# Attention prologue: splitting the next tile's heads inside the current row maximum, deferring some query stacks into the next tile's row maximum, and interleaving the projection products

A Trainium2 kernel in raw Bass, reviewed for correctness before it was run.

## The reference

~~~python
import numpy as np
import jax
import jax.numpy as jnp
def _softmax(x, axis=-1):
    return jax.nn.softmax(x, axis=axis)
def _gelu(x):
    return jax.nn.gelu(x, approximate=True)
def _silu(x):
    return jax.nn.silu(x)
def _sigmoid(x):
    return jax.nn.sigmoid(x)
def _layernorm(x, axis=-1, eps=1e-05):
    m = jnp.mean(x, axis=axis, keepdims=True)
    v = jnp.var(x, axis=axis, keepdims=True)
    return (x - m) / jnp.sqrt(v + eps)
def _scatter_add(tgt, idx, src, axis=0):
    return tgt.at[idx].add(src)
def _segment_sum(src, seg, n):
    return jax.ops.segment_sum(src, seg, n)
kernel_name = 'mk_adaln_d1_jaxref_r4_22f9aa'
def setup_inputs(seed: int=0):
    np.random.seed(seed)
    _w = jnp.asarray
    def _L0_attn_setup():
        import jax, jax.numpy as jnp
        import numpy as np
        EPS = 1e-06
        ROPE_BASE = 10000.0
        def rmsnorm(x, w):
            return x * jax.lax.rsqrt(jnp.mean(x * x, axis=-1, keepdims=True) + EPS) * w
        def apply_rope(x, seq_axis_len):
            hd = x.shape[-1]
            inv_freq = 1.0 / ROPE_BASE ** (jnp.arange(0, hd, 2, dtype=jnp.float32) / hd)
            ang = jnp.arange(seq_axis_len, dtype=jnp.float32)[:, None] * inv_freq[None, :]
            cos = jnp.concatenate([jnp.cos(ang), jnp.cos(ang)], axis=-1)
            sin = jnp.concatenate([jnp.sin(ang), jnp.sin(ang)], axis=-1)
            x1, x2 = (x[..., :hd // 2], x[..., hd // 2:])
            rot = jnp.concatenate([-x2, x1], axis=-1)
            return x * cos + rot * sin
        key = jax.random.key(seed)
        ks = jax.random.split(key, 9)
        B, S, D, H = (2, 512, 512, 16)
        hd = D // H
        s = 0.02
        return {'x': jax.random.normal(ks[0], (B, S, D), dtype=jnp.float32), 'Wq': jax.random.normal(ks[1], (D, D), dtype=jnp.float32) * s, 'Wk': jax.random.normal(ks[2], (hd, D), dtype=jnp.float32) * s, 'Wv': jax.random.normal(ks[3], (hd, D), dtype=jnp.float32) * s, 'Wo': jax.random.normal(ks[4], (D, D), dtype=jnp.float32) * s, 'w_pre': jnp.ones((D,), dtype=jnp.float32), 'w_qn': jnp.ones((hd,), dtype=jnp.float32), 'w_kn': jnp.ones((hd,), dtype=jnp.float32)}
    _L0_attn_in = _L0_attn_setup()
    def _L0_ffn_setup():
        import jax, jax.numpy as jnp
        import numpy as np
        from jax import lax
        E = 64
        H = 512
        I = 176
        G = 8
        TOPK_GROUP = 4
        K = 8
        B, S = (2, 512)
        N = B * S
        CAP = 2 * N * K // E
        SCALE = 2.5
        def _route(x, router_weight, e_bias):
            logits = x.astype(jnp.float32) @ router_weight.astype(jnp.float32).T
            scores = jax.nn.sigmoid(logits)
            sc = scores + e_bias
            n = x.shape[0]
            group_scores = lax.top_k(sc.reshape(n, G, E // G), 2)[0].sum(-1)
            grp_idx = lax.top_k(group_scores, TOPK_GROUP)[1]
            group_mask = jnp.zeros((n, G), jnp.float32).at[jnp.arange(n)[:, None], grp_idx].set(1.0)
            score_mask = jnp.repeat(group_mask, E // G, axis=1)
            masked = jnp.where(score_mask > 0, sc, 0.0)
            topk_idx = lax.top_k(masked, K)[1]
            topk_w = jnp.take_along_axis(scores, topk_idx, axis=1)
            topk_w = topk_w / (topk_w.sum(-1, keepdims=True) + 1e-20)
            return (topk_idx, topk_w * SCALE)
        def _moe_experts(x, topk_idx, topk_w, w_gate, w_up, w_down):
            n = x.shape[0]
            flat_e = topk_idx.reshape(-1)
            rows = jnp.repeat(jnp.arange(n), K)
            oh = jax.nn.one_hot(flat_e, E, dtype=jnp.int32)
            pos = jnp.cumsum(oh, axis=0) - oh
            pos = jnp.take_along_axis(pos, flat_e[:, None], axis=1)[:, 0]
            valid = (pos < CAP).astype(x.dtype)
            p = jnp.minimum(pos, CAP - 1)
            buf = jnp.zeros((E, CAP, H), x.dtype).at[flat_e, p].add(x[rows] * valid[:, None])
            g = jnp.einsum('ech,ehi->eci', buf, w_gate)
            u = jnp.einsum('ech,ehi->eci', buf, w_up)
            y = jnp.einsum('eci,eih->ech', jax.nn.silu(g) * u, w_down)
            y_tok = y[flat_e, p] * (topk_w.reshape(-1) * valid)[:, None]
            return jnp.zeros((n, H), x.dtype).at[rows].add(y_tok)
        def _shared_mlp(x, sh_gate, sh_up, sh_down):
            return jax.nn.silu(x @ sh_gate) * (x @ sh_up) @ sh_down
        key = jax.random.key(seed)
        ks = jax.random.split(key, 9)
        f32 = jnp.float32
        return {'hidden_states': jax.random.normal(ks[0], (B, S, H), f32), 'router_weight': jax.random.normal(ks[1], (E, H), f32) * (2.0 / H) ** 0.5, 'e_bias': jnp.zeros((E,), f32), 'w_gate': jax.random.normal(ks[2], (E, H, I), f32) * (1.0 / H) ** 0.5, 'w_up': jax.random.normal(ks[3], (E, H, I), f32) * (1.0 / H) ** 0.5, 'w_down': jax.random.normal(ks[4], (E, I, H), f32) * (1.0 / I) ** 0.5, 'sh_gate': jax.random.normal(ks[5], (H, I), f32) * (1.0 / H) ** 0.5, 'sh_up': jax.random.normal(ks[6], (H, I), f32) * (1.0 / H) ** 0.5, 'sh_down': jax.random.normal(ks[7], (I, H), f32) * (1.0 / I) ** 0.5}
    _L0_ffn_in = _L0_ffn_setup()
    _L0_c = _w((lambda *s: np.random.randn(*s).astype(np.float32) * 0.05)(2, 512))
    _L0_wmod = _w((lambda *s: np.random.randn(*s).astype(np.float32) * 0.05)(512, 6 * 512) * 512 ** (-0.5))
    _d = {'L0_attn_x': _L0_attn_in['x'], 'L0_attn_Wq': _L0_attn_in['Wq'], 'L0_attn_Wk': _L0_attn_in['Wk'], 'L0_attn_Wv': _L0_attn_in['Wv'], 'L0_attn_Wo': _L0_attn_in['Wo'], 'L0_attn_w_pre': _L0_attn_in['w_pre'], 'L0_attn_w_qn': _L0_attn_in['w_qn'], 'L0_attn_w_kn': _L0_attn_in['w_kn'], 'L0_ffn_router_weight': _L0_ffn_in['router_weight'], 'L0_ffn_e_bias': _L0_ffn_in['e_bias'], 'L0_ffn_w_gate': _L0_ffn_in['w_gate'], 'L0_ffn_w_up': _L0_ffn_in['w_up'], 'L0_ffn_w_down': _L0_ffn_in['w_down'], 'L0_ffn_sh_gate': _L0_ffn_in['sh_gate'], 'L0_ffn_sh_up': _L0_ffn_in['sh_up'], 'L0_ffn_sh_down': _L0_ffn_in['sh_down'], 'L0_c': _L0_c, 'L0_wmod': _L0_wmod}
    _x0 = _d['L0_attn_x']
    _d['L0_attn_x'] = jax.random.normal(jax.random.fold_in(jax.random.key(seed), 1), (2, 1024, 512), dtype=_x0.dtype)
    del _x0
    return _d
def reference(L0_attn_x, L0_attn_Wq, L0_attn_Wk, L0_attn_Wv, L0_attn_Wo, L0_attn_w_pre, L0_attn_w_qn, L0_attn_w_kn, L0_ffn_router_weight, L0_ffn_e_bias, L0_ffn_w_gate, L0_ffn_w_up, L0_ffn_w_down, L0_ffn_sh_gate, L0_ffn_sh_up, L0_ffn_sh_down, L0_c, L0_wmod):
    def _L0_attn_ref(x, Wq, Wk, Wv, Wo, w_pre, w_qn, w_kn):
        import jax, jax.numpy as jnp
        import numpy as np
        EPS = 1e-06
        ROPE_BASE = 10000.0
        def rmsnorm(x, w):
            return x * jax.lax.rsqrt(jnp.mean(x * x, axis=-1, keepdims=True) + EPS) * w
        def apply_rope(x, seq_axis_len):
            hd = x.shape[-1]
            inv_freq = 1.0 / ROPE_BASE ** (jnp.arange(0, hd, 2, dtype=jnp.float32) / hd)
            ang = jnp.arange(seq_axis_len, dtype=jnp.float32)[:, None] * inv_freq[None, :]
            cos = jnp.concatenate([jnp.cos(ang), jnp.cos(ang)], axis=-1)
            sin = jnp.concatenate([jnp.sin(ang), jnp.sin(ang)], axis=-1)
            x1, x2 = (x[..., :hd // 2], x[..., hd // 2:])
            rot = jnp.concatenate([-x2, x1], axis=-1)
            return x * cos + rot * sin
        B, S, D = x.shape
        H = 16
        hd = D // H
        scale = hd ** (-0.5)
        q = (x @ Wq.T).reshape(B, S, H, hd).transpose(0, 2, 1, 3)
        k = x @ Wk.T
        v = x @ Wv.T
        q = apply_rope(q, S)
        k = apply_rope(k, S)
        q = rmsnorm(q, w_qn)
        k = rmsnorm(k, w_kn)
        scores = jnp.einsum('bhqd,bkd->bhqk', q, k) * scale
        causal = jnp.tril(jnp.ones((S, S), dtype=bool))
        scores = jnp.where(causal, scores, jnp.finfo(scores.dtype).min)
        attn = jax.nn.softmax(scores, axis=-1)
        out = jnp.einsum('bhqk,bkd->bhqd', attn, v)
        out = out.transpose(0, 2, 1, 3).reshape(B, S, D)
        out = rmsnorm(out, w_pre)
        return out @ Wo.T
    def _L0_ffn_ref(hidden_states, router_weight, e_bias, w_gate, w_up, w_down, sh_gate, sh_up, sh_down):
        import jax, jax.numpy as jnp
        import numpy as np
        from jax import lax
        E = 64
        H = 512
        I = 176
        G = 8
        TOPK_GROUP = 4
        K = 8
        B, S = (2, 512)
        N = B * S
        CAP = 2 * N * K // E
        SCALE = 2.5
        def _route(x, router_weight, e_bias):
            logits = x.astype(jnp.float32) @ router_weight.astype(jnp.float32).T
            scores = jax.nn.sigmoid(logits)
            sc = scores + e_bias
            n = x.shape[0]
            group_scores = lax.top_k(sc.reshape(n, G, E // G), 2)[0].sum(-1)
            grp_idx = lax.top_k(group_scores, TOPK_GROUP)[1]
            group_mask = jnp.zeros((n, G), jnp.float32).at[jnp.arange(n)[:, None], grp_idx].set(1.0)
            score_mask = jnp.repeat(group_mask, E // G, axis=1)
            masked = jnp.where(score_mask > 0, sc, 0.0)
            topk_idx = lax.top_k(masked, K)[1]
            topk_w = jnp.take_along_axis(scores, topk_idx, axis=1)
            topk_w = topk_w / (topk_w.sum(-1, keepdims=True) + 1e-20)
            return (topk_idx, topk_w * SCALE)
        def _moe_experts(x, topk_idx, topk_w, w_gate, w_up, w_down):
            n = x.shape[0]
            flat_e = topk_idx.reshape(-1)
            rows = jnp.repeat(jnp.arange(n), K)
            oh = jax.nn.one_hot(flat_e, E, dtype=jnp.int32)
            pos = jnp.cumsum(oh, axis=0) - oh
            pos = jnp.take_along_axis(pos, flat_e[:, None], axis=1)[:, 0]
            valid = (pos < CAP).astype(x.dtype)
            p = jnp.minimum(pos, CAP - 1)
            buf = jnp.zeros((E, CAP, H), x.dtype).at[flat_e, p].add(x[rows] * valid[:, None])
            g = jnp.einsum('ech,ehi->eci', buf, w_gate)
            u = jnp.einsum('ech,ehi->eci', buf, w_up)
            y = jnp.einsum('eci,eih->ech', jax.nn.silu(g) * u, w_down)
            y_tok = y[flat_e, p] * (topk_w.reshape(-1) * valid)[:, None]
            return jnp.zeros((n, H), x.dtype).at[rows].add(y_tok)
        def _shared_mlp(x, sh_gate, sh_up, sh_down):
            return jax.nn.silu(x @ sh_gate) * (x @ sh_up) @ sh_down
        orig_shape = hidden_states.shape
        x = hidden_states.reshape(-1, H)
        topk_idx, topk_w = _route(x, router_weight, e_bias)
        moe_out = _moe_experts(x, topk_idx, topk_w.astype(x.dtype), w_gate, w_up, w_down)
        out = moe_out + _shared_mlp(x, sh_gate, sh_up, sh_down)
        return out.reshape(orig_shape)
    x = L0_attn_x
    mod = (_silu(L0_c) @ L0_wmod).reshape(L0_c.shape[0], 6, 1, -1)
    sa, ca, ga, sb, cb, gb = (mod[:, 0], mod[:, 1], mod[:, 2], mod[:, 3], mod[:, 4], mod[:, 5])
    ga = (2 * (ga >= 0) - 1) * jnp.maximum(jnp.abs(ga), 0.25)
    gb = (2 * (gb >= 0) - 1) * jnp.maximum(jnp.abs(gb), 0.25)
    h = _layernorm(x, axis=-1) * (1 + ca) + sa
    x = x + ga * _L0_attn_ref(h, L0_attn_Wq, L0_attn_Wk, L0_attn_Wv, L0_attn_Wo, L0_attn_w_pre, L0_attn_w_qn, L0_attn_w_kn)
    h = _layernorm(x, axis=-1) * (1 + cb) + sb
    x = x + gb * _L0_ffn_ref(h, L0_ffn_router_weight, L0_ffn_e_bias, L0_ffn_w_gate, L0_ffn_w_up, L0_ffn_w_down, L0_ffn_sh_gate, L0_ffn_sh_up, L0_ffn_sh_down)
    return x
_drawn_inputs = setup_inputs
def setup_inputs(seed=0):
    import zlib
    import numpy as np
    out = dict(_drawn_inputs(seed))
    spreads = {'L0_attn_w_pre': (1.0, 0.2),
     'L0_attn_w_qn': (1.0, 0.2),
     'L0_attn_w_kn': (1.0, 0.555),
     'L0_ffn_e_bias': (0.0, 0.1)}
    factors = {}
    for name, (base, spread) in spreads.items():
        noise = np.random.default_rng([zlib.crc32(name.encode()), seed]).standard_normal(out[name].shape)
        drawn = base * np.exp(spread * noise) if base else spread * noise
        out[name] = jnp.asarray(drawn.astype(out[name].dtype))
    for name, factor in factors.items():
        out[name] = (out[name] * factor).astype(out[name].dtype)
    return out
~~~

## The kernel before

This version passed the check below.

Parts that the change does not touch are left out, as marked.

~~~python
import concourse.bass as bass
from concourse import mybir
from contextlib import ExitStack
B, S, D = 2, 1024, 512
H, HD = 16, 32
P = 128
NTOK = B * S
TPB = S // P
NT = NTOK // P
CH = 512
TPC = CH // P
QC = S // CH
KC = D // P
GH = 4
NG = H // GH
E, EI, TOPK, GROUPS, TOPG = 64, 176, 8, 8, 4
CAP = 2 * 1024 * TOPK // E
HALVES = CAP // P
NSLOT = E * CAP
ROUTED_SCALE = 2.5
LN_EPS, RMS_EPS = 1e-5, 1e-6
EXTRA = CAP
IA = 112
IB = EI - IA
NSH = NTOK // CAP
UNITS_B = sum(NG * 2 * TPC * (qc + 1) for qc in range(QC))
PVS_B = UNITS_B // 2
C_ID = 0
C_COS = P
C_SIN = C_COS + TPB * HD
C_EROW = C_SIN + TPB * HD
C_TRI = C_EROW + E
C_TRASH = C_TRI + GROUPS * GROUPS
NCONST = C_TRASH + TPB * TOPK
def build_program(nc, x, c_t, wmod, wq_t, wkv_t, wo_t, w_pre, w_qn, w_kn, router_t, e_bias,
                  gate_up, w_down, sh_gate_up, sh_down, consts, masks, tokids, slot_init, out):
    f32, f32r, bf16, i32 = mybir.dt.float32, mybir.dt.float32r, mybir.dt.bfloat16, mybir.dt.int32
    ALU, ACT, AX = mybir.AluOpType, mybir.ActivationFunctionType, mybir.AxisListType
    ds = bass.ds
    h2_dram = nc.dram_tensor("h2_dram", [NTOK + EXTRA, D + E], f32).ap()
    acc_dram = nc.dram_tensor("acc_dram", [NTOK + EXTRA, D], f32).ap()
    rows_dram = nc.dram_tensor("rows_dram", [B, 4 * D], f32).ap()
    slot_dram = nc.dram_tensor("slot_dram", [NSLOT + TPB * TOPK * P, 1], i32).ap()
    ctx = ExitStack()
    with ctx:
        def sem(name):
            return ctx.enter_context(nc.semaphore(name))
        def sb(where, name, shape, dt=f32):
            return where.enter_context(nc.sbuf_tensor(name, shape, dt))
# ... lines 50 to 96 left out
        RG = TPB * GROUPS
# ... lines 98 to 181 left out
        ps = ctx.enter_context(nc.psum_tensor("ps", [P, 8, 512], f32))
# ... lines 183 to 215 left out
        (s_var, s_rstd, s_xn, s_xT, s_hT, s_q, s_qk, s_square, s_rope, s_ms, s_rr, s_parts, s_pack, s_packT, s_mm,
         s_max, s_nmax, s_st, s_qT) = (sem("s_" + n) for n in (
             "var", "rstd", "xn", "xT", "hT", "q", "qk", "square", "rope", "ms", "rr", "parts", "pack", "packT", "mm",
             "max", "nmax", "st", "qT"))
        s_sc, s_exp, s_mask, s_pv, s_on, s_sq = (sem("s_" + n) for n in ("sc", "exp", "mask", "pv", "on", "sq"))
        (s_oss, s_oms, s_orstd, s_at, s_atd, s_var2, s_rstd2, s_h2, s_h2t, s_h2T, s_lg, s_ex, s_sel, s_pos,
         s_pay) = (sem("s_" + n) for n in (
             "oss", "oms", "orstd", "at", "atd", "var2", "rstd2", "h2", "h2t", "h2T", "lg", "ex", "sel", "pos",
             "pay"))
        s_T, s_xa, s_xd, s_gu, s_act, s_hidden, s_hh, s_hid, s_dn, s_ya, s_yd = (sem("s_e" + n) for n in (
            "T", "xa", "xd", "gu", "act", "hidden", "hh", "hid", "dn", "ya", "yd"))
        s_guh, s_gul, s_dh, s_dl, s_dp, s_shh, s_shl = (sem("s_" + n) for n in (
            "guh", "gul", "dh", "dl", "dp", "shh", "shl"))
        s_from, s_to, s_fin = sem("s_from"), sem("s_to"), sem("s_fin")
        s_ot = sem("s_ot")
        s_yfree = sem("s_yfree")
        s_step = sem("s_step")
        def hold(eng, semaphore, value):
            eng.wait_ge(semaphore, value)
            eng.sem_inc(s_step, 1)
        def xtile(t):
            return xres[:, ds(t, 1), :].rearrange("p a n -> p (a n)")
        def rows(b, tile):
            return tile[:, ds(b, 1), :].rearrange("p a n -> p (a n)")
        BESIDE = (TPC, TPC + 1)
        KEYS = NG * TPC
        MAXES = [sum(2 * H if j in BESIDE else H for j in range(i)) for i in range(TPB + 1)]
        def unit_of(b, qc, g, kt, pr):
            return b * UNITS_B + qc * (NG * 2 * TPC) + g * (2 * TPC * (qc + 1)) + (2 * kt + pr)
        def stack_bank(i, q4):
            return 7 - q4 % 2 if i in BESIDE else 5 + 2 * (q4 % 2)
        def beside(i, slot):
            return (i - TPC) * (H // 2) + slot // 2
        AT_PROJECT, AT_TURN, AT_LOGITS = 1, 5, 7
        OUT_BANKS = (4, 6, 2, 3)
        STORED = (TPC + TPC // 2, TPC // 2)
        SLOTTED = 16 * TPB * TOPK
        block = ctx.enter_context(nc.Block())
        @block.sync
        def _(sp):
            sp.dma_start(ct_s[:, :, :], c_t).then_inc(s_mod_in, 16)
            wv = wmod.rearrange("(c p) n -> p c n", p=P)
            xv = x.rearrange("(t p) n -> p t n", p=P)
            sp.dma_start(wmod_s[:, :, 0:2 * D], wv[:, :, 0:2 * D]).then_inc(s_mod_in, 16)
            for c in range(4):
                sp.dma_start(xres[:, 4 * c:4 * c + 4, :], xv[:, 4 * c:4 * c + 4, :]).then_inc(s_x, 16)
            for k in range(2):
                cols = slice((2 + 2 * k) * D, (4 + 2 * k) * D)
                sp.dma_start(wmod_s[:, :, cols], wv[:, :, cols]).then_inc(s_rows_in[k], 16)
            sp.dma_start(slot_dram[0:NSLOT, :].rearrange("(p s) c -> p (s c)", p=P), slot_init).then_inc(s_slot_init, 16)
            sp.wait_ge(s_rows, 1)
            sp.dma_start(rows_dram, mod_rows[:, :, :].rearrange("b n d -> b (n d)")).then_inc(s_rows_out, 16)
            sp.wait_ge(s_rows_out, 16)
            for b in range(B):
                sp.dma_start(mods[:, :, b, :], rows_dram[b, :].rearrange("(n d) -> n d", d=D).unsqueeze(0)
                             .to_broadcast([P, 4, D])).then_inc(s_gates, 16)
            sp.wait_ge(s_zero, 1)
# ... lines 273 to 327 left out
        def _(pool):
# ... lines 329 to 356 left out
            with pool.Fori(0, B) as b:
                head_rms(b, 0)
                hold(pool, s_pay, b + 1)
                for i in range(TPB):
                    if i + 1 < TPB:
                        head_rms(b, i + 1)
                    if i in BESIDE:
                        for k in range(beside(i, 0), beside(i, H)):
                            causal(b, 0, k // TPC, k % TPC)
                    if i == BESIDE[1]:
                        row_rms(b, 0)
                    fill_slots(i)
# ... lines 369 to 427 left out
        def _(act):
# ... lines 429 to 441 left out
            def modulate(b, i):
                t = b * TPB + i
                hold(act, s_xT, t + 1)
                hold(act, s_q, b * TPB + max(i - 1, 0))
                for cc in range(KC):
                    last = act.activation(hT[:, i % 2, cc, :], ps[:, 6, cc * P:(cc + 1) * P], ACT.Identity,
                                          bias=mcol[:, 0, cc, ds(b, 1)], scale=mcol[:, 1, cc, ds(b, 1)])
                last.then_inc(s_hT, 1)
            def project(b, i):
                t = b * TPB + i
                hold(act, s_rope, t)
                hold(act, s_on, b * (QC * NG))
                act.wait_ge(s_q, t + 1)
                act.activation(qk[:, 0:H, :], ps[:, 6 if i - 2 in BESIDE else 4, :].rearrange("p (h d) -> p h d", d=HD), ACT.Copy)
                act.activation(qk[:, H, :], ps[:, 7, 0:HD], ACT.Copy)
                act.activation(v_sb[:, i, :], ps[:, 7, HD:2 * HD], ACT.Copy).then_inc(s_qk, 1)
                act.wait_ge(s_qk, t + 1)
                act.activation(sq[:, :, :], qk[:, :, :], ACT.Square).then_inc(s_square, 1)
            def pack(b, i):
                t = b * TPB + i
                act.wait_ge(s_pack, t + 1)
                act.activation(qpT[:, :, :], ps[:, 6 if i in BESIDE else 5, :].rearrange("p (g t) -> p g t", t=P), ACT.Copy)
                act.activation(kT[:, i * P:i * P + P], ps[:, 7, 0:P], ACT.Copy)
                for j in range(GH):
                    r = slice(HD * j, HD * j + HD)
                    last = act.activation(kpad[r, j, i * P:i * P + P], ps[r, 7, P:2 * P], ACT.Copy)
                last.then_inc(s_packT, 1)
            def stack(b, i):
                ii = i % TPC
                for q4 in range(NG):
                    act.wait_ge(s_st, (b * TPB + i) * NG + q4 + 1)
                    act.activation(qT[:, GH * q4:GH * q4 + GH, ii * P:ii * P + P],
                                   ps[:, stack_bank(i, q4), :].rearrange("p (g t) -> p g t", t=P), ACT.Copy)\
                       .then_inc(s_qT, 1)
            act.wait_ge(s_modv, 1)
            act.wait_ge(s_rows_out, 16)
# ... lines 478 to 484 left out
                    act.activation(probs[:, kt % 2, 2 * pr:2 * pr + 2, off:CH],
                                   pair(buffers[pr])[:, :, off:CH], ACT.Exp).then_inc(s_exp, 1)
            def exponentials(b, qc):
                with act.Fori(0, NG) as g:
                    for kt in range(TPC * (qc + 1)):
                        exponentials_of(b, qc, g, kt, (0, 1))
                        if kt == AT_TURN + 1:
                            rows_T(b * TPB + g, 6, 0, b * TPB + g)
            def rows_T(t, bank, slot, routed):
                hold(act, s_lg, routed)
                act.wait_ge(s_h2t, t + 1)
                act.activation(h2T[:, slot, :, :], ps[:, bank, :].rearrange("p (c t) -> p c t", t=P), ACT.Copy)\
                   .then_inc(s_h2T, 1)
            with act.Fori(0, B) as b:
                hold(act, s_wts_out, b * 16)
                modulate(b, 0)
                modulate(b, 1)
                project(b, 0)
                modulate(b, 2)
                project(b, 1)
                for i in range(TPB):
                    pack(b, i)
                    if i in BESIDE:
                        for k in range(beside(i, 0), beside(i, H)):
                            exponentials_of(b, 0, k // TPC, k % TPC, (0, 0))
                    if i + 2 < TPB:
                        project(b, i + 2)
                    if i + 3 < TPB:
                        modulate(b, i + 3)
                    if i == BESIDE[1]:
                        stack(b, i - 1)
                    if i != BESIDE[0]:
                        stack(b, i)
                exponentials(b, 1)
                for ii in range(TPC):
                    rows_T(b * TPB + (TPC + ii), ii % 2, ii % 2, b * TPB + (TPC + max(ii - 1, 0)))
                hold(act, s_lg, (b + 1) * TPB)
                act.activation(ex[:, :, :], ps[:, 7, :].rearrange("p (t e) -> p t e", e=E), ACT.Exp,
                               scale=-1.0).then_inc(s_ex, 1)
            flat = "p a n -> p (a n)"
            def rows_hi(n, p):
                hold(act, s_gu, n + 1)
                act.wait_ge(s_T, n + 3)
                act.activation(x_hi[p][:, :, :].rearrange(flat), pair(0).rearrange(flat), ACT.Copy).then_inc(s_xa, 1)
            def gates(n, p):
                hold(act, s_hidden, n + 1)
                act.wait_ge(s_gu, n + 3)
                act.activation(gact_a[p][:, :], ps[0:IA, 2 + p, 0:CAP], ACT.Silu)
                act.activation(gact_b[p][:, :], ps[0:IB, 4 + p, 0:CAP], ACT.Silu).then_inc(s_act, 1)
            def hidden_hi(n, p):
                hold(act, s_dn, n + 1)
                act.wait_ge(s_hidden, n + 3)
                act.activation(hid_hi[p][0:IA, 0, :], hid[:, 0, :], ACT.Copy)
                for r in range(2):
                    last = act.activation(hid_hi[p][r * IB:(r + 1) * IB, 1, :], hid[0:IB, 1, :], ACT.Copy)
                last.then_inc(s_hh, 1)
            def split_down(hi, whole):
# ... lines 542 to 558 left out
            hidden_hi(0, 0)
            def step(n, p):
                gates(n + 1, 1 - p)
                rows_hi(n + 2, p)
                hidden_hi(n + 1, 1 - p)
            with act.Fori(0, NSH // 2 - 1) as i:
                for p in range(2):
                    step(i * 2 + p, p)
            up_hi(0, 0, 1)
            step(NSH - 2, 0)
            up_hi(1, 1, 1)
            down_hi(0, 0, 1)
            step(NSH - 1, 1)
            def weighted(e, p):
                hold(act, s_yfree, e)
# ... lines 574 to 576 left out
            with act.Fori(0, E // 2 - 1) as i:
                for p in range(2):
                    e = i * 2 + p
                    up_hi(e + 2, p, i + 2)
                    down_hi(e + 1, 1 - p, i + (1 + p))
                    step(e + NSH, p)
                    weighted(e, p)
            down_hi(E - 1, 1, E // 2)
# ... lines 585 to 593 left out
        def _(pe):
            pe.wait_ge(s_silu, 1)
            for m in range(2):
                for cc in range(KC):
                    for k in range(KC):
                        col = (m * KC + cc) * B
                        last = pe.matmul(ps[:, 0, col:col + B], wmod_s[:, k, m * D + cc * P:m * D + (cc + 1) * P],
                                         silu_c[:, k, :], start=(k == 0), stop=(k == KC - 1))
            last.then_inc(s_mod, 1)
            for n, m in enumerate((2, 3, 4, 5)):
                pe.wait_ge(s_rows_in[n // 2], 16)
                for k in range(KC):
                    last = pe.matmul(ps[0:B, 1 + n, :], silu_c[:, k, :], wmod_s[:, k, m * D:(m + 1) * D],
                                     start=(k == 0), stop=(k == KC - 1))
                last.then_inc(s_mod, 1)
            pe.wait_ge(s_small, 112)
            pe.wait_ge(s_weights, 64)
            pe.wait_ge(s_ready, 2)
            pe.sem_inc(s_pv, 2)
            def turn_x(b, i):
                t = b * TPB + i
                pe.wait_ge(s_hT, t)
                pe.wait_ge(s_xn, t + 1)
                for cc in range(KC):
                    last = pe.transpose(ps[:, 6, cc * P:(cc + 1) * P], xn[:, i % 2, cc * P:(cc + 1) * P], ident)
                last.then_inc(s_xT, 1)
            def project(b, i, step):
                t = b * TPB + i
                cc = step % KC
                if step == 0:
                    pe.wait_ge(s_hT, t + 1)
                if step < KC:
                    pe.matmul(ps[:, 6 if i - 2 in BESIDE else 4, :], hT[:, i % 2, cc, :], wq[:, cc, :], start=(cc == 0), stop=(cc == KC - 1))
                else:
                    last = pe.matmul(ps[:, 7, 0:2 * HD], hT[:, i % 2, cc, :], wkv[:, cc, :],
                                     start=(cc == 0), stop=(cc == KC - 1))
                    if step == 2 * KC - 1:
                        last.then_inc(s_q, 1)
            def pack(b, i):
                t = b * TPB + i
                pe.wait_ge(s_parts, t + 1)
                pe.wait_ge(s_qk, t + min(2, TPB - i))
                pe.wait_ge(s_qT, (t - 1 if i == BESIDE[1] else t) * NG)
                if i == BESIDE[1]:
                    pe.wait_ge(s_hT, t + 3)
                pe.transpose(ps[:, 7, 0:P], ks[:, :], ident)
                pe.transpose(ps[:, 7, P:2 * P], kh4[:, :, :].rearrange("p j d -> p (j d)"), ident)
                for g in range(NG):
                    last = pe.transpose(ps[:, 6 if i in BESIDE else 5, g * P:(g + 1) * P],
                                        qh[:, GH * g:GH * g + GH, :].rearrange("p j d -> p (j d)"), ident)
                last.then_inc(s_pack, 1)
            def row_max(b, i):
                t = b * TPB + i
                pe.wait_ge(s_packT, t + 1)
                width = (i + 1) * P
                step = 2 if width <= 512 else 1
                reduced = b * MAXES[TPB] + MAXES[i]
                for h in range(H):
                    if i < TPB - 2 and h % 2:
                        project(b, i + 2, h // 2)
                    query, heads_k = qpT[:, h // GH, :], kpad[:, h % GH, :]
                    if i in BESIDE:
                        pe.wait_ge(s_max, reduced + max(2 * h - 1, 0))
                        pe.matmul(ps[:, 2, :], query, heads_k[:, 0:512], start=True, stop=True).then_inc(s_mm, 1)
                        pe.wait_ge(s_max, reduced + 2 * h)
                        pe.matmul(ps[:, 3, 0:width - 512], query, heads_k[:, 512:width], start=True, stop=False)
                        last = ps[:, 3, width - P - 512:width - 512]
                    else:
                        buf = h // step
                        if h % step == 0:
                            pe.wait_ge(s_max, reduced + max(buf - 1, 0) * step)
                        flat = pair(buf % 2).rearrange("p a n -> p (a n)")
                        at = (h % step) * 512
                        for lo in range(0, width, 512):
                            hi = min(lo + 512, width)
                            pe.matmul(flat[:, at + lo:at + hi], query, heads_k[:, lo:hi], start=True, stop=(hi < width))
                        last = flat[:, at + width - P:at + width]
                    pe.matmul(last, ident_b[:, :], bias_b[:, :], start=False, stop=True).then_inc(s_mm, 1)
                    if i in BESIDE:
                        k = beside(i, h)
                        scores(b, 0, k // TPC, k % TPC, h % 2, 0, 2)
                        behind = k - 2 + h % 2
                        if behind >= 0:
                            (values if h % 2 else sums)(b, 0, behind // TPC, behind % TPC)
            def stack(b, i):
                t = b * TPB + i
                pe.wait_ge(s_nmax, t + 1)
                if i < TPB - 2:
                    pe.wait_ge(s_qk, t + (4 if i == BESIDE[0] else 3))
                if i == BESIDE[0]:
                    pe.wait_ge(s_hT, t + 4)
                if i == BESIDE[1]:
                    pe.wait_ge(s_qT, t * NG)
                for q4 in range(NG):
                    if q4 >= 2:
                        pe.wait_ge(s_qT, t * NG + (q4 - 1))
                    for j in range(GH):
                        last = pe.transpose(ps[:, stack_bank(i, q4), j * P:(j + 1) * P], qs[:, i % 2, GH * q4 + j, :], ident)
                    last.then_inc(s_st, 1)
            def scores(b, qc, g, kt, pr, buffer, free):
                off = max(0, kt - TPC * qc) * P
                hold(pe, s_exp, unit_of(b, qc, g, kt, pr) + free)
                for jj in range(2):
                    last = pe.matmul(ps[:, 2 * buffer + jj, off:CH], kT[:, kt * P:kt * P + P],
                                     qT[:, ds(g * GH + (2 * pr + jj), 1), off:CH], start=True, stop=True)
                last.then_inc(s_sc, 1)
            def accumulate(qc, kt, bank, left):
                off = max(0, kt - TPC * qc) * P
                for j in range(GH):
                    last = pe.matmul(ps[HD * j:HD * j + HD, bank, off:CH], left, probs[:, kt % 2, j, off:CH],
                                     start=(kt == 0), stop=(kt == TPC * (qc + 1) - 1))
                return last
            def values(b, qc, g, kt):
                if kt == 0:
                    pe.wait_ge(s_on, b * (QC * NG) + qc * NG + g)
                if kt >= TPC * qc:
                    pe.wait_ge(s_mask, b * (QC * NG * TPC) + qc * (NG * TPC) + g * TPC + (kt - TPC * qc + 1))
                else:
                    pe.wait_ge(s_exp, unit_of(b, qc, g, kt, 0) + 4)
                accumulate(qc, kt, 4, v_sb[:, kt, :])
            def sums(b, qc, g, kt):
                accumulate(qc, kt, 5, ones[:, :]).then_inc(s_pv, 1)
            def attend(b):
                kts = 2 * TPC
                hold(pe, s_qT, (b + 1) * (TPB * NG))
                with pe.Fori(0, NG) as g:
                    for kt in range(kts):
# ... lines 721 to 744 left out
            def turn(t, bank, slot):
                pe.wait_ge(s_h2, t + 1)
                for cc in range(KC):
                    last = pe.transpose(ps[:, bank, cc * P:(cc + 1) * P], h2[:, slot, cc * P:(cc + 1) * P], ident)
                last.then_inc(s_h2t, 1)
            def logits(t, i, slot):
                pe.wait_ge(s_h2T, t + 1)
                for cc in range(KC):
                    last = pe.matmul(ps[:, 7, ds(i * E, E)], h2T[:, slot, cc, :], rw[:, cc, :],
                                     start=(cc == 0), stop=(cc == KC - 1))
                last.then_inc(s_lg, 1)
            def finish_chunk(b):
# ... lines 757 to 769 left out
                        pe.matmul(dst, ones_b[:, :], sel_b[:, before, :], start=False, stop=False)
                    last = pe.matmul(dst, upper_b[:, :], sel_b[:, i, :], start=False, stop=True)
                last.then_inc(s_pos, 1)
            with pe.Fori(0, B) as b:
                turn_x(b, 0)
                turn_x(b, 1)
                pe.wait_ge(s_pay, b + 1)
                for step in range(2 * KC):
                    project(b, 0, step)
                turn_x(b, 2)
                pe.wait_ge(s_qk, b * TPB + 1)
                for step in range(2 * KC):
                    project(b, 1, step)
                for i in range(TPB):
                    pack(b, i)
                    row_max(b, i)
                    if i + 3 < TPB:
                        if i in BESIDE:
                            pe.wait_ge(s_qk, b * TPB + (i + 3))
                        turn_x(b, i + 3)
                    if i == BESIDE[1]:
                        sums(b, 0, NG - 1, TPC - 2)
                        values(b, 0, NG - 1, TPC - 1)
                        sums(b, 0, NG - 1, TPC - 1)
                        stack(b, i - 1)
                    if i != BESIDE[0]:
                        stack(b, i)
                    if i == BESIDE[1]:
                        square_sums(b, 0)
                attend(b)
                square_sums(b, 1)
                finish_chunk(b)
                count(b)
            pe.sem_inc(s_T, 2)
            pe.sem_inc(s_gu, 2)
            pe.sem_inc(s_dn, 2)
            def turn_rows(n, p, arrived, loads):
                pe.wait_ge(s_xa, n)
                pe.wait_ge(s_xd, n)
                pe.wait_ge(arrived[p], loads * 32)
                for cc in range(KC):
                    for h in range(HALVES):
                        col = (cc % 2) * CAP + h * P
                        last = pe.transpose(ps[:, cc // 2, col:col + P], xg[p][:, h, cc * P:(cc + 1) * P], ident)
                last.then_inc(s_T, 1)
            def up(n, p, w_hi, w_lo):
                pe.wait_ge(s_hidden, n + 1)
                pe.wait_ge(s_xa, n + 1)
                both = (ps[:, 4 + p, 0:CAP], IA, 2 * IB)
                gate = (ps[0:IA, 2 + p, 0:CAP], 0, IA)
                upper = (ps[0:IA, 2 + p, CAP:2 * CAP], IA + 2 * IB, IA)
                parts = ((w_hi, x_hi[p]), (w_lo, x_hi[p]), (w_hi, x_lo[p]))
                def products(to, k):
                    dst, col, wide = to
                    w, rows_t = parts[k]
                    for cc in range(KC):
                        last = pe.matmul(dst, w[:, cc, col:col + wide], rows_t[:, cc, :],
                                         start=(k == 0 and cc == 0), stop=(k == 2 and cc == KC - 1))
                    return last
                for to in (both, gate):
# ... lines 830 to 882 left out
        def _(dve):
# ... lines 884 to 914 left out
            dve.wait_ge(s_weights, 64)
            for cc in range(KC):
                dve.tensor_scalar(wo[:, cc, :], wo[:, cc, :], wpre[:, cc:cc + 1], None, ALU.mult)
            for n in range(4):
                dve.wait_ge(s_mod, n + 2)
# ... lines 920 to 922 left out
                elif n == 2:
                    dve.tensor_scalar(dst, src, 1.0, None, ALU.add)
                else:
                    dve.drain()
                    dve.tensor_scalar(gate_t[:, :], src, 0.0, 0.5, ALU.is_ge, ALU.subtract)
# ... lines 928 to 935 left out
            dve.sem_inc(s_ready, 1)
            def normalise(b, i):
                dve.wait_ge(s_xT, b * TPB + max(i - 1, 0))
                t = b * TPB + i
                dve.tensor_scalar(xn[:, i % 2, :], xtile(t), mv[:, ds(t, 1), 0], rstd[:, ds(t, 1)],
                                  ALU.subtract, ALU.mult).then_inc(s_xn, 1)
            def rotate(b, i):
                t = b * TPB + i
                half = HD // 2
                shape = [P, H + 1, half]
                dve.drain()
                dve.wait_ge(s_qk, t + 1)
                dve.tensor_tensor(t1[:, :, :], qk[:, :, :], cos[:, i, :].unsqueeze(1).to_broadcast([P, H + 1, HD]), ALU.mult)
                dve.tensor_tensor(t2[:, :, 0:half], qk[:, :, half:HD],
                                  sin[:, i, 0:half].unsqueeze(1).to_broadcast(shape), ALU.mult)
                dve.tensor_tensor(t2[:, :, half:HD], qk[:, :, 0:half],
                                  sin[:, i, half:HD].unsqueeze(1).to_broadcast(shape), ALU.mult)
                dve.wait_ge(s_square, t + 1)
                dve.reduce_sum(ssq[:, :], sq[:, :, :], AX.X).then_inc(s_rope, 1)
                dve.drain()
                dve.tensor_scalar(ms[:, :], ssq[:, :], 1.0 / HD, RMS_EPS, ALU.mult, ALU.add).then_inc(s_ms, 1)
                dve.tensor_tensor(qr[:, :, :], t1[:, :, :], t2[:, :, :], ALU.add)
            def split(b, i):
                t = b * TPB + i
                q_parts = qs[:, i % 2, :, :]
                dve.wait_ge(s_rr, t + 1)
                dve.tensor_tensor(t2[:, :, :], qr[:, :, :], rr[:, :].unsqueeze(2).to_broadcast([P, H + 1, HD]), ALU.mult)
                dve.drain()
                dve.wait_ge(s_st, (b * TPB + max(i - 1, 0)) * NG)
                dve.tensor_copy(q_parts[:, :, 0:HD].bitcast(f32r), t2[:, 0:H, :])
                dve.tensor_copy(q_parts[:, :, HD:2 * HD].bitcast(f32r), t2[:, 0:H, :])
                dve.tensor_tensor(t1[:, H, :], t2[:, H, :], wkq[:, :], ALU.mult)
                dve.drain()
                dve.wait_ge(s_pack, t)
                dve.tensor_copy(qh[:, :, :].bitcast(f32r), t2[:, 0:H, :])
                dve.tensor_copy(ks[:, 0:HD].bitcast(f32r), t1[:, H, :])
                dve.tensor_copy(ks[:, 2 * HD:3 * HD].bitcast(f32r), t1[:, H, :])
                dve.tensor_copy(kh4[:, :, :].bitcast(f32r), t1[:, H, :].unsqueeze(1).to_broadcast([P, GH, HD]))
                dve.tensor_tensor(q_parts[:, :, 2 * HD:3 * HD].bitcast(f32r), t2[:, 0:H, :], q_parts[:, :, 0:HD],
                                  ALU.subtract)
                dve.drain()
                dve.tensor_tensor(ks[:, HD:2 * HD].bitcast(f32r), t1[:, H, :], ks[:, 0:HD], ALU.subtract)\
                   .then_inc(s_parts, 1)
            def row_max(b, i):
                t = b * TPB + i
                q_parts = qs[:, i % 2, :, :]
                width = (i + 1) * P
                step = 2 if width <= 512 else 1
                reduced = b * MAXES[TPB] + MAXES[i]
                for h in range(0, H, step):
                    if h == 12 and i + 3 < TPB:
                        normalise(b, i + 3)
                    if i in BESIDE:
                        k = beside(i, h) - 2
                        if h % 2 and k >= 0 and k % TPC == TPC - 1:
                            divide(b, 0, k // TPC)
                        for half, n in enumerate((512, width - 512)):
                            dve.wait_ge(s_mm, reduced + (2 * h + half + 1))
                            dve.tensor_reduce(nmax[:, half, h:h + 1], ps[:, 2 + half, 0:n], AX.X, ALU.max, negate=True)\
                               .then_inc(s_max, 1)
                    else:
                        dve.wait_ge(s_mm, reduced + (h + step))
                        buf = pair(h // step % 2)
                        scores = buf[:, :, 0:width] if step == 2 else buf.rearrange("p a n -> p (a n)")[:, 0:width]
                        dve.tensor_reduce(nmax[:, 0, h:h + step], scores, AX.X, ALU.max, negate=True).then_inc(s_max, step)
                dve.drain()
                if i in BESIDE:
                    dve.tensor_tensor(nmax[:, 0, :], nmax[:, 0, :], nmax[:, 1, :], ALU.min)
                    dve.drain()
                dve.tensor_copy(q_parts[:, :, 3 * HD].bitcast(f32r), nmax[:, 0, :])
                dve.drain()
                dve.tensor_tensor(q_parts[:, :, 3 * HD + 1].bitcast(f32r), nmax[:, 0, :], q_parts[:, :, 3 * HD],
                                  ALU.subtract).then_inc(s_nmax, 1)
            def begin_squares(b, qc):
                dve.wait_ge(s_oss, b * QC + qc)
                dve.memset(osq[:, :], 0.0)
                dve.drain()
            def divide(b, qc, g):
# ... lines 1014 to 1044 left out
            def shift(b, qc, ii, slot):
# ... lines 1046 to 1048 left out
                dve.wait_ge(s_init, 32)
                dve.wait_ge(s_h2_out[slot], (b * STORED[slot] + (ii if qc == 0 else TPC * (1 - slot) + ii // 2)) * 16)
                dve.wait_ge(s_h2t, b * TPB + (ii if qc == 0 else TPC + max(ii - 1, 0)))
                dve.tensor_scalar(row, xtile(t), mv2[:, slot, 0:1], rstd2[:, slot:slot + 1], ALU.subtract, ALU.mult)
                dve.drain()
# ... lines 1054 to 1124 left out
                dve.tensor_copy(seen_b[:, :], seen[:, :])
                dve.tensor_scalar(hv[:, :, :], pos, float(P), 1.0 - P * P, ALU.is_ge, ALU.mult)
                dve.scalar_tensor_tensor(valid[:, :, :], pos, float(CAP), sel[:, :, :], ALU.is_lt, ALU.mult)
                dve.drain()
                dve.scalar_tensor_tensor(key[:, :, :], pos, float(P), hv[:, :, :], ALU.mult, ALU.add)
                dve.drain()
                dve.tensor_tensor(key[:, :, :], key[:, :, :], erow.unsqueeze(1).to_broadcast(all_e), ALU.add)
                dve.drain()
                dve.tensor_tensor(key[:, :, :], key[:, :, :], valid[:, :, :], ALU.mult)
                dve.drain()
                for ii in range(TPB):
                    dve.max(key8[:, ii, :], key[:, ii, :])
                dve.drain()
                dve.wait_ge(s_slot, (b + 1) * SLOTTED)
                dve.tensor_copy(pay[:, :], tokid[:, ds(b * TPB, TPB)])
                dve.scalar_tensor_tensor(miss8[:, :, :], key8[:, :, :], 0.0, trash, ALU.is_equal, ALU.mult)
                dve.drain()
                dve.scalar_tensor_tensor(idx8[:, :, :], key8[:, :, :], -1.0, miss8[:, :, :], ALU.add, ALU.add)\
                   .then_inc(s_pay, 1)
            dve.wait_ge(s_rstd, 1)
            with dve.Fori(0, B) as b:
                normalise(b, 0)
                normalise(b, 1)
                rotate(b, 0)
                normalise(b, 2)
                dve.drain()
                for i in range(TPB):
                    split(b, i)
                    if i + 1 < TPB:
                        rotate(b, i + 1)
                    if i == BESIDE[0]:
                        begin_squares(b, 0)
                    row_max(b, i)
                    if i == BESIDE[1]:
                        divide(b, 0, NG - 1)
                        mean_square(b, 0)
                begin_squares(b, 1)
                with dve.Fori(0, NG) as g:
                    residual(b, 0, g, 6, 0)
                    shift(b, 0, g, 0)
                    divide(b, 1, g)
                mean_square(b, 1)
                residual(b, 1, 0, OUT_BANKS[0], 0)
                for ii in range(TPC):
                    if ii + 1 < TPC:
                        residual(b, 1, ii + 1, OUT_BANKS[ii + 1], (ii + 1) % 2)
                    shift(b, 1, ii, ii % 2)
                route(b)
            dve.drain()
            for p in range(2):
                dve.memset(hid_lo[p][IB:2 * IB, 1, :].bitcast(f32), 0.0)
            dve.drain()
            dve.sem_inc(s_hidden, 2)
# ... lines 1178 to 1204 left out
            def take_weights(e, p):
                dve.wait_ge(s_xa, e + (NSH + 1))
                dve.tensor_copy(weight[:, ds(e * HALVES, HALVES)], xg[p][:, :, ds(e + D, 1)].rearrange("p h a -> p (h a)"))
            def step(n, p, expert=None):
                hidden(n + 1, 1 - p)
                if expert is not None:
# ... lines 1211 to 1231 left out
            with dve.Fori(0, NSH // 2 - 1) as i:
                for p in range(2):
                    n = i * 2 + p
                    step(n, p)
                    shared_out(n, p, rows(i // (NSH // 2 // B), gb))
            up_lo(0, 0)
            step(NSH - 2, 0, 0)
            shared_out(NSH - 2, 0, gb[:, B - 1, :])
            up_lo(1, 1)
            down_lo(0, 0)
            step(NSH - 1, 1, 1)
            shared_out(NSH - 1, 1, gb[:, B - 1, :])
            def weighted(e, p):
# ... lines 1245 to 1248 left out
            with dve.Fori(0, E // 2 - 1) as i:
                for p in range(2):
                    e = i * 2 + p
                    up_lo(e + 2, p)
                    down_lo(e + 1, 1 - p)
                    step(e + NSH, p, e + 2)
                    weighted(e, p)
            down_lo(E - 1, 1)
# ... lines 1257 to 1260 left out
            for c in range(NT // TPC):
                dve.wait_ge(s_fin_in[c], 16)
                part = fin_acc[:, c, :, :]
                dve.tensor_tensor(part, part, gb[:, c // QC, :].unsqueeze(1).to_broadcast([P, TPC, D]), ALU.mult)
                dve.drain()
                xc = xres[:, TPC * c:TPC * c + TPC, :]
                dve.tensor_tensor(xc, xc, part, ALU.add).then_inc(s_fin, 1)
def shape_constants(np):
    p = np.arange(P)
# ... lines 1270 to 1287 left out
def kernel(**inputs):
# ... lines 1289 to 1318 left out
    args = [nc.dram_tensor(f"in_{n}", v.shape, mybir.dt.from_np(v.dtype), kind="ExternalInput").ap()
            for n, v in arrays.items()]
    out = nc.dram_tensor("out", (NTOK, D), mybir.dt.float32, kind="ExternalOutput").ap()
# ... lines 1322 to 1325 left out
~~~

## The change

The change shortens the per-tile chain between the vector engine and the tensor engine. The vector engine splits tile i+1 at head 12 of tile i's row maximum, so the next pack need not wait for that row maximum to end. For tiles 0, 1, 2 and 6 the tensor engine postpones the query stack to head 1 of the following row maximum. Projection products move behind the score products and interleave the two halves, and the key/value half waits for `s_qT` so that its bank can first serve the postponed stack.

~~~diff
--- before.py
+++ after.py
@@ -243,8 +243,10 @@
         def unit_of(b, qc, g, kt, pr):
             return b * UNITS_B + qc * (NG * 2 * TPC) + g * (2 * TPC * (qc + 1)) + (2 * kt + pr)
         def stack_bank(i, q4):
             return 7 - q4 % 2 if i in BESIDE else 5 + 2 * (q4 % 2)
+        EARLY, LATER = (1, 2, 3, 4, 5, 7), (0, 1, 2, 6)
+        PRODUCTS = ((0, 0), (0, 1), (1, 0), (0, 2), (1, 1), (0, 3), (1, 2), (1, 3))
         def beside(i, slot):
             return (i - TPC) * (H // 2) + slot // 2
         AT_PROJECT, AT_TURN, AT_LOGITS = 1, 5, 7
         OUT_BANKS = (4, 6, 2, 3)
@@ -506,15 +508,17 @@
                     pack(b, i)
                     if i in BESIDE:
                         for k in range(beside(i, 0), beside(i, H)):
                             exponentials_of(b, 0, k // TPC, k % TPC, (0, 0))
+                    if i - 1 in LATER:
+                        stack(b, i - 1)
                     if i + 2 < TPB:
                         project(b, i + 2)
                     if i + 3 < TPB:
                         modulate(b, i + 3)
                     if i == BESIDE[1]:
                         stack(b, i - 1)
-                    if i != BESIDE[0]:
+                    if i != BESIDE[0] and i not in LATER:
                         stack(b, i)
                 exponentials(b, 1)
                 for ii in range(TPC):
                     rows_T(b * TPB + (TPC + ii), ii % 2, ii % 2, b * TPB + (TPC + max(ii - 1, 0)))
@@ -618,12 +622,14 @@
                     last = pe.transpose(ps[:, 6, cc * P:(cc + 1) * P], xn[:, i % 2, cc * P:(cc + 1) * P], ident)
                 last.then_inc(s_xT, 1)
             def project(b, i, step):
                 t = b * TPB + i
-                cc = step % KC
+                part, cc = PRODUCTS[step]
                 if step == 0:
                     pe.wait_ge(s_hT, t + 1)
-                if step < KC:
+                if (part, cc) == (1, 0) and i - 3 in LATER:
+                    pe.wait_ge(s_qT, (t - 2) * NG)
+                if part == 0:
                     pe.matmul(ps[:, 6 if i - 2 in BESIDE else 4, :], hT[:, i % 2, cc, :], wq[:, cc, :], start=(cc == 0), stop=(cc == KC - 1))
                 else:
                     last = pe.matmul(ps[:, 7, 0:2 * HD], hT[:, i % 2, cc, :], wkv[:, cc, :],
                                      start=(cc == 0), stop=(cc == KC - 1))
@@ -632,9 +638,9 @@
             def pack(b, i):
                 t = b * TPB + i
                 pe.wait_ge(s_parts, t + 1)
                 pe.wait_ge(s_qk, t + min(2, TPB - i))
-                pe.wait_ge(s_qT, (t - 1 if i == BESIDE[1] else t) * NG)
+                pe.wait_ge(s_qT, (t - 1 if i == BESIDE[1] or i - 1 in LATER else t) * NG)
                 if i == BESIDE[1]:
                     pe.wait_ge(s_hT, t + 3)
                 pe.transpose(ps[:, 7, 0:P], ks[:, :], ident)
                 pe.transpose(ps[:, 7, P:2 * P], kh4[:, :, :].rearrange("p j d -> p (j d)"), ident)
@@ -648,10 +654,8 @@
                 width = (i + 1) * P
                 step = 2 if width <= 512 else 1
                 reduced = b * MAXES[TPB] + MAXES[i]
                 for h in range(H):
-                    if i < TPB - 2 and h % 2:
-                        project(b, i + 2, h // 2)
                     query, heads_k = qpT[:, h // GH, :], kpad[:, h % GH, :]
                     if i in BESIDE:
                         pe.wait_ge(s_max, reduced + max(2 * h - 1, 0))
                         pe.matmul(ps[:, 2, :], query, heads_k[:, 0:512], start=True, stop=True).then_inc(s_mm, 1)
@@ -674,8 +678,12 @@
                         scores(b, 0, k // TPC, k % TPC, h % 2, 0, 2)
                         behind = k - 2 + h % 2
                         if behind >= 0:
                             (values if h % 2 else sums)(b, 0, behind // TPC, behind % TPC)
+                    if h == 1 and i - 1 in LATER:
+                        stack(b, i - 1)
+                    if i < TPB - 2 and h % 2:
+                        project(b, i + 2, h // 2)
             def stack(b, i):
                 t = b * TPB + i
                 pe.wait_ge(s_nmax, t + 1)
                 if i < TPB - 2:
@@ -791,9 +799,9 @@
                         sums(b, 0, NG - 1, TPC - 2)
                         values(b, 0, NG - 1, TPC - 1)
                         sums(b, 0, NG - 1, TPC - 1)
                         stack(b, i - 1)
-                    if i != BESIDE[0]:
+                    if i != BESIDE[0] and i not in LATER:
                         stack(b, i)
                     if i == BESIDE[1]:
                         square_sums(b, 0)
                 attend(b)
@@ -957,8 +965,9 @@
                 dve.tensor_tensor(qr[:, :, :], t1[:, :, :], t2[:, :, :], ALU.add)
             def split(b, i):
                 t = b * TPB + i
                 q_parts = qs[:, i % 2, :, :]
+                dve.drain()
                 dve.wait_ge(s_rr, t + 1)
                 dve.tensor_tensor(t2[:, :, :], qr[:, :, :], rr[:, :].unsqueeze(2).to_broadcast([P, H + 1, HD]), ALU.mult)
                 dve.drain()
                 dve.wait_ge(s_st, (b * TPB + max(i - 1, 0)) * NG)
@@ -984,8 +993,10 @@
                 reduced = b * MAXES[TPB] + MAXES[i]
                 for h in range(0, H, step):
                     if h == 12 and i + 3 < TPB:
                         normalise(b, i + 3)
+                    if h == 12 and i + 1 in EARLY:
+                        split(b, i + 1)
                     if i in BESIDE:
                         k = beside(i, h) - 2
                         if h % 2 and k >= 0 and k % TPC == TPC - 1:
                             divide(b, 0, k // TPC)
@@ -1146,11 +1157,11 @@
                 normalise(b, 0)
                 normalise(b, 1)
                 rotate(b, 0)
                 normalise(b, 2)
-                dve.drain()
                 for i in range(TPB):
-                    split(b, i)
+                    if i not in EARLY:
+                        split(b, i)
                     if i + 1 < TPB:
                         rotate(b, i + 1)
                     if i == BESIDE[0]:
                         begin_squares(b, 0)
~~~

## The check

The check is the build for the chip, then a run in the instruction-level simulator with its race detector on. The run must end, and the outputs must be finite and agree with the reference within bounds. The ways it can end:

A. it passes
B. a data race: two accesses to the same memory (SBUF, PSUM or DRAM) that nothing orders, a PSUM bank conflict among them
C. a semaphore race: a wait that different increments can meet, or an increment or clear that is not ordered with a wait and can change what the wait sees
D. deadlock or hang: instructions wait on each other for ever, whether the build finds the cycle, the simulator stops, or the run times out
E. NaN or inf turns up in an output or on the way
F. wrong values: finite, but they differ from the reference by more than the check allows
G. a read of memory that was never written or still holds another tile's data, or an access out of bounds
H. the build refuses the kernel: no space, an operand or instruction that the hardware rules do not allow, or a check of the builder such as low-precision accumulation
I. the chip stops the program with an error

## The review, before the run

**Split order on the vector engine.** The order is now split0, rotate1, row_max0[split1], rotate2, row_max1[split2], and so on. Split 6 stays in its old place.
- `qr`, `rr`, `t1`, `t2`: split(i) still precedes rotate(i+1). The new `dve.drain()` at the head of `split` covers the `qr` write. Safe.
- `qs` slots: split(i+1) waits for `s_st` >= (b*8+i)*4, meaning stack(i-1) has been read out. Stacks 0, 1 and 2 are issued at head 1 of row_max 1, 2 and 3, before head 12. Stacks 3 and 5 precede row_max 4 and 6. Safe, with no cycle.
- `qh`, `ks`, `kh4`: `dve.wait_ge(s_pack, t)` asks for pack(i), which precedes row_max(i). Safe.
- Head 12 exists for step 1 and for step 2. Split 6 still follows `divide` and `mean_square`, so pack(6) may overwrite bank 5.

**Banks 0 to 3.** `s_parts` no longer implies that the previous row maximum is finished. The first buffer still waits for `s_max` >= `reduced`, which covers every earlier reduction. Safe.

**Projection.** The interleaved groups lie in different banks (4 or 6, and 7). Each starts at cc=0 and ends at cc=3, and step 7 is the last product, so `s_q` is right. For row_max 1, 2 and 3, `pe.wait_ge(s_qT, (t - 2) * NG)` lets the key/value group enter bank 7 only after the whole postponed stack has been copied out.

**Pack.** With i-1 in `LATER`, the wait drops to (t-1)*NG, since stack(i-1) is not yet issued. Its banks 5 and 7 were freed by older stacks. Pack(4) still waits for stack 3, which on the scalar engine follows modulate(6), so bank 6 is free.

**Engine order.** Both the scalar and the tensor engine handle stacks as 0, 1, 2, 3, 4, 5, 6, 7, with 0, 1, 2, 4 and 6 after the following pack. Counts match at 32 per batch. No deadlock found.

**Least trusted: stack(6) followed by stack(7).** Both use `5 + 2 * (q4 % 2)`, so banks 5, 7, 5, 7. Formerly pack(7) waited for `s_qT` >= t*NG = 28 (batch 0), so stack 6 was fully copied out before anything reused these banks. Now pack(7) waits for 24 only.

Stack(6) runs at head 1 of row_max(7). Its own waits, `pe.wait_ge(s_qT, t * NG + (q4 - 1))`, reach 25 and 26. They prove only that quarters 0 and 1 were copied. Quarters 2 (bank 5) and 3 (bank 7) signal 27 and 28.

Stack(7) then writes bank 5 at q4=0 and bank 7 at q4=1. Before those writes it waits only for `s_nmax` >= 8:
- The `s_qk` wait is skipped, because 7 is not below `TPB - 2`.
- The `BESIDE[1]` wait on `s_qT` is for tile 5 only.
- The new wait in `project` never runs, because row_max(7) has no projection.
- For tile 3 that wait does run, through project(5), so stack(3) after stack(2) is covered.

`s_nmax` gives no indirect edge. The vector engine's row_max(7) depends on `s_mm` from the tensor engine, with no split or normalise inside it. Row_max(7) on the tensor engine waits for `s_packT` and `s_max`. `s_packT` comes from the scalar engine's pack(7), which precedes its stack(6) copies.

So the scalar engine's reads of banks 5 and 7 for stack 6 and the tensor engine's overwrite by stack 7 are unordered, in both batches. Fourteen heads of scores lie between them, so the values would probably be right. A detector that follows semaphores should still report it. The Trainium skill's PSUM page asks for semaphore guards per bank and quadrant between engines.

**Numerics, shapes, dtypes.** Unchanged; the accumulation order within each product group is the same.

Chances: A 17%, B 74%, C 2%, D 3%, E 0.5%, F 2%, G 0.5%, H 0.5%, I 0.5%.
Forecast: B

## The result

The version failed with a data race.

~~~text
RaceCondition: Single-core race (core 0)
WRITE(nmax) without proper synchronization with prior op READ(nmax) which is DVE instruction #346, but this WRITE is only synchronized with DVE instructions through #345.
Prior Instruction I-5855 : DVE TensorTensor out=[dt.float32r@qs_set+97:[[4096, 128], [128, 16]]] in=[dt.float32@nmax_set:[[32, 128], [1, 16]], dt.float32@qs_set+96:[[4096, 128], [128, 16]]] op=AluOpType.subtract  update:S[s_nmax]++1
Current Instruction I-5859 : DVE TensorReduce wait:S[s_mm]>=R[DVE_tmp_5856] out=[dt.float32@nmax_set:[[32, 128], [1, 1]]] in=[dt.float32@ps_set:[[4096, 128], [1, 1024]]] op=AluOpType.max axis=AxisListType.X negate=True  update:S[s_max]++1
~~~

## The repair

A later version passed the same check. Against the failing version:

~~~diff
--- before.py
+++ after.py
@@ -684,19 +684,19 @@
                     if i < TPB - 2 and h % 2:
                         project(b, i + 2, h // 2)
             def stack(b, i):
                 t = b * TPB + i
                 pe.wait_ge(s_nmax, t + 1)
                 if i < TPB - 2:
                     pe.wait_ge(s_qk, t + (4 if i == BESIDE[0] else 3))
                 if i == BESIDE[0]:
                     pe.wait_ge(s_hT, t + 4)
-                if i == BESIDE[1]:
+                if i == BESIDE[1] or i - 1 in LATER:
                     pe.wait_ge(s_qT, t * NG)
                 for q4 in range(NG):
                     if q4 >= 2:
                         pe.wait_ge(s_qT, t * NG + (q4 - 1))
                     for j in range(GH):
                         last = pe.transpose(ps[:, stack_bank(i, q4), j * P:(j + 1) * P], qs[:, i % 2, GH * q4 + j, :], ident)
                     last.then_inc(s_st, 1)
             def scores(b, qc, g, kt, pr, buffer, free):
                 off = max(0, kt - TPC * qc) * P
@@ -985,18 +985,19 @@
                 dve.drain()
                 dve.tensor_tensor(ks[:, HD:2 * HD].bitcast(f32r), t1[:, H, :], ks[:, 0:HD], ALU.subtract)\
                    .then_inc(s_parts, 1)
             def row_max(b, i):
                 t = b * TPB + i
                 q_parts = qs[:, i % 2, :, :]
                 width = (i + 1) * P
                 step = 2 if width <= 512 else 1
                 reduced = b * MAXES[TPB] + MAXES[i]
+                dve.drain()
                 for h in range(0, H, step):
                     if h == 12 and i + 3 < TPB:
                         normalise(b, i + 3)
                     if h == 12 and i + 1 in EARLY:
                         split(b, i + 1)
                     if i in BESIDE:
                         k = beside(i, h) - 2
                         if h % 2 and k >= 0 and k % TPC == TPC - 1:
                             divide(b, 0, k // TPC)
~~~

## Which parts matter

Each of these was run through the same check:

- only the part of the repair at lines 693 to 693 (from `if i == BESIDE[1]:`) of the failing version: failed with a data race, as before
- only the part of the repair at lines 994 to 994 (from `for h in range(0, H, step):`) of the failing version: failed with a data race ("PsumBankConflict: PSUM bank conflict (core 0): PE WRITE(ps) and the earlier Activation READ(ps) both use PSUM bank 5, partitions 0-31, and nothing orders them: the earlier instruction is Activation instruction #183 and engine PE is only synchronized with Activation instructions through #182. Two engines may not access one 2048-byte PSUM bank within the same 32-partition quadrant at the same time, reads included and whether or not their bytes overlap (here partitions 0-127 on Activation and 0-127 on PE): the bank is one single-ported RAM per partition and")

## Why

**Placing the reported race.** The current instruction is a `TensorReduce` over 1024 PSUM columns. Width is `(i + 1) * P`, so this is tile 7, and its output is one column at the start of `nmax`, so this is h=0. The prior instruction subtracts into `qs_set+97`. That is column `3 * HD + 1` of slot 0, so the tile is even. It is the closing `dve.tensor_tensor(q_parts[:, :, 3 * HD + 1]...)` of tile 6's `row_max`. That subtract reads `nmax[:, 0, :]`, and tile 7's first reduction overwrites `nmax[:, 0, 0:1]`. The batch is not shown.

**Why nothing orders them.** Orderings existed before the change, these two among them, and the change removed them.

- On the vector engine, `split(b, 7)` stood between the two row maxima and contained several `dve.drain()` calls. Tile 7 is in `EARLY`, so its split now runs at head 12 of tile 6's `row_max`. Tiles 0 to 6 still run `rotate(b, i + 1)` before `row_max`, and `rotate` begins with a drain. Tile 7 fails `if i + 1 < TPB`, so it goes straight from row_max(6) into row_max(7). The last drain is the one in front of the subtract, which agrees with "only synchronized with DVE instructions through #345".
- On the tensor engine, stack(6) stood before pack(7), and `stack` waits for `s_nmax`, which the subtract raises. The reduction's own `s_mm` wait therefore used to carry that order. Tile 6 is in `LATER`, so stack(6) now comes at h == 1, after h=0's products. Before those products the tensor engine waits for `s_parts`, `s_qk`, `s_qT`, `s_packT` and `s_max` >= `reduced`. The `s_max` wait reaches only tile 6's last reduction, not the subtract.

**The repair of it.** The new `dve.drain()` before the head loop of `row_max` makes the vector engine finish the subtract before the reduction writes. That is real ordering, not a silenced check. It runs for every tile, though by the code shown only tile 7 lacked a drain.

**A second fault.** With only that drain, the run failed with a bank 5 conflict between a tensor-engine write and a scalar-engine read. Stack(6) and stack(7) both use banks 5, 7, 5, 7. Formerly pack(7) waited until all of stack 6 had been copied. After the change pack(7) waits for stacks 0 to 5, and the waits inside stack(6) prove that quarters 0 and 1 of stack 6 were copied. Stack(7) could then write bank 5 while the copy of quarter 2 was still unproven. The message's "#183" against "through #182" fits quarters 2 and 1.

The wait extended by `or i - 1 in LATER` makes stack(7) wait for `t * NG`, which is every quarter of stack 6. It also fires for tiles 1, 2 and 3. There the wait in `project` for `s_qT` at `(t - 2) * NG` had already given the order, so it adds nothing.

**What the runs decide.** The wait alone still failed with a data race as before, and the drain alone failed on bank 5. Both together passed, so both parts are needed. The nmax race came first because row_max(7) at h=0 precedes stack(7).

**Not settled.** The bank message does not name the tile. Tile 7 follows from elimination in the code shown. Whether putting stack(6) back before row_max(7) would have been enough is not run.

## On a chip

Harm from the reported race is unlikely: the subtract reads 16 columns, while the reduction must stream 1024 before its one result is written, and the same-engine hazard measured on the Trainium skill's VectorE page is a read after a write, not this order. The bank 5 conflict would matter more if the accesses overlapped, since the skill's PSUM page reports an error and corrupted reads for such collisions, but fourteen heads of scores lie between the two stacks. This rests on those pages and the code; no chip run is shown.

## The review in hindsight

The letter was right, and the fault named as least trusted was real: the drain-only run failed on bank 5 between the tensor and scalar engines, as the review had worked out for stack(6) and stack(7). It was not the first failure, however.

The buffer walk on the vector engine covered `qr`, `rr`, `t1`, `t2`, `qs`, `qh`, `ks` and `kh4`, but never `nmax`. The step "Split order on the vector engine" checked what the moved split reads and writes. It did not ask what the drains inside the split had been ordering at the old place. The review even noted of tile 7 that there is "no split or normalise inside it", without asking what stood in front of it.

Listing the vector engine's calls for the last tiles would have shown it: split(6), rotate(7), row_max(6) with split(7) inside, then row_max(7). No call lies between the last two, `row_max` ends on a read of `nmax`, and it begins with a write of it. The other route is closed as well: the tensor engine waits for tile 6's `s_nmax` inside stack(6), which now comes after the products of heads 0 and 1 of row_max(7).

## What to carry to other kernels

When a block of code moves, list the drains and waits inside it, and find which accesses around its old place relied on them, including buffers that the block itself never touches. Check the last trip of the loop separately, because a guard such as `if i + 1 < TPB` can remove the only remaining drain there. When a step on another engine is deferred, the semaphores it waited for may no longer cover the work that used to follow it, so recount both buffer reuse and PSUM bank reuse. One run may report only the first race: here two independent faults each failed the check.
